# A change to a kernel

A Trainium2 kernel in raw Bass for eight cores. Each change is traced through the code before it is run; then its result is given, and at the end why.

## The reference

~~~python
import numpy as np
import jax
import jax.numpy as jnp
def _softmax(x, axis=-1):
    return jax.nn.softmax(x, axis=axis)
def _gelu(x):
    return jax.nn.gelu(x, approximate=True)
def _silu(x):
    return jax.nn.silu(x)
def _sigmoid(x):
    return jax.nn.sigmoid(x)
def _layernorm(x, axis=-1, eps=1e-05):
    m = jnp.mean(x, axis=axis, keepdims=True)
    v = jnp.var(x, axis=axis, keepdims=True)
    return (x - m) / jnp.sqrt(v + eps)
def _scatter_add(tgt, idx, src, axis=0):
    return tgt.at[idx].add(src)
def _segment_sum(src, seg, n):
    return jax.ops.segment_sum(src, seg, n)
kernel_name = 'mk_seq_preln_d1_jaxref_r4_5c32e5'
def setup_inputs(seed: int=0):
    np.random.seed(seed)
    _w = jnp.asarray
    def _L0_attn_setup():
        import jax, jax.numpy as jnp
        import numpy as np
        B, T, D, C = (4, 2048, 256, 64)
        key = jax.random.key(seed)
        k1, k2, k3 = jax.random.split(key, 3)
        out = jax.random.normal(k1, (B, T, D), jnp.float32)
        W_write = jax.random.normal(k2, (D, D), jnp.float32) / np.float32(np.sqrt(D))
        W_read = jax.random.normal(k3, (D, D), jnp.float32) / np.float32(np.sqrt(D))
        decay = jnp.float32(4.6)
        log_alpha = jnp.log(jnp.float32(0.03))
        return {'out': out, 'W_write': W_write, 'W_read': W_read, 'decay': decay, 'log_alpha': log_alpha}
    _L0_attn_in = _L0_attn_setup()
    def _L0_ffn_setup():
        import jax, jax.numpy as jnp
        import numpy as np
        HID = 256
        INTER = 1024
        RDIM = 128
        HEADS = 4
        NUM_EXPERTS = 4096
        NUM_KEYS = 128
        TOPK = 8
        B, T = (2, 512)
        key = jax.random.key(seed)
        ks = jax.random.split(key, 8)
        s = lambda fan_in: 1.0 / np.sqrt(fan_in)
        return {'hidden_states': jax.random.normal(ks[0], (B, T, HID), jnp.float32), 'Wq': jax.random.normal(ks[1], (HEADS * RDIM, HID), jnp.float32) * s(HID), 'keys': jax.random.normal(ks[2], (HEADS, NUM_KEYS, 2, RDIM // 2), jnp.float32) * s(RDIM // 2), 'down_embed': jax.random.normal(ks[3], (NUM_EXPERTS, HID), jnp.float32) * 0.02, 'up_embed': jax.random.normal(ks[4], (NUM_EXPERTS, HID), jnp.float32) * 0.02, 'Wg': jax.random.normal(ks[5], (INTER, HID), jnp.float32) * s(HID), 'Wu': jax.random.normal(ks[6], (INTER, HID), jnp.float32) * s(HID), 'Wd': jax.random.normal(ks[7], (HID, INTER), jnp.float32) * s(INTER)}
    _L0_ffn_in = _L0_ffn_setup()
    _d = {'L0_attn_out': _L0_attn_in['out'], 'L0_attn_W_write': _L0_attn_in['W_write'], 'L0_attn_W_read': _L0_attn_in['W_read'], 'L0_attn_decay': _L0_attn_in['decay'], 'L0_attn_log_alpha': _L0_attn_in['log_alpha'], 'L0_ffn_Wq': _L0_ffn_in['Wq'], 'L0_ffn_keys': _L0_ffn_in['keys'], 'L0_ffn_down_embed': _L0_ffn_in['down_embed'], 'L0_ffn_up_embed': _L0_ffn_in['up_embed'], 'L0_ffn_Wg': _L0_ffn_in['Wg'], 'L0_ffn_Wu': _L0_ffn_in['Wu'], 'L0_ffn_Wd': _L0_ffn_in['Wd']}
    _x0 = _d['L0_attn_out']
    _d['L0_attn_out'] = jax.random.normal(jax.random.fold_in(jax.random.key(seed), 1), (8, 512, 256), dtype=_x0.dtype)
    del _x0
    return _d
def reference(L0_attn_out, L0_attn_W_write, L0_attn_W_read, L0_attn_decay, L0_attn_log_alpha, L0_ffn_Wq, L0_ffn_keys, L0_ffn_down_embed, L0_ffn_up_embed, L0_ffn_Wg, L0_ffn_Wu, L0_ffn_Wd):
    def _L0_attn_ref(out, W_write, W_read, decay, log_alpha):
        import jax, jax.numpy as jnp
        import numpy as np
        B, T, D, C = (4, 2048, 256, 64)
        Bd, Td, Dd = out.shape
        nC = Td // C
        out32 = out.astype(jnp.float32)
        gamma = jax.nn.sigmoid(decay)
        log_gamma = jnp.log(gamma)
        v = out32 @ W_write.T
        wk = jnp.pad(out32[:, :-1], ((0, 0), (1, 0), (0, 0)))
        rk = out32
        p = jnp.arange(C)
        diffs = jnp.maximum(p[:, None] - 1 - p[None, :], 0)
        causal = (p[:, None] > p[None, :]).astype(jnp.float32)
        M = jnp.exp(diffs * log_gamma) * causal
        dec_inter = gamma ** p
        gw = gamma ** (C - 1 - p)
        gC = gamma ** C
        def chunk(x):
            return x.reshape(Bd, nC, C, Dd).transpose(1, 0, 2, 3)
        rk_c, wk_c, v_c = (chunk(rk), chunk(wk), chunk(v))
        def body(W, xs):
            r, w, vv = xs
            inter = jnp.einsum('bde,bce->bcd', W, r) * dec_inter[None, :, None]
            S = jnp.einsum('bcd,bed->bce', r, w)
            intra = jnp.einsum('bce,bed->bcd', S * M, vv)
            W_new = gC * W + jnp.einsum('bcd,bce->bde', vv * gw[None, :, None], w)
            return (W_new, inter + intra)
        W0 = jnp.zeros((Bd, Dd, Dd), jnp.float32)
        _, reads = jax.lax.scan(body, W0, (rk_c, wk_c, v_c))
        reads = reads.transpose(1, 0, 2, 3).reshape(Bd, Td, Dd)
        alpha = jnp.exp(log_alpha)
        return out + alpha * (reads @ W_read.T).astype(out.dtype)
    def _L0_ffn_ref(hidden_states, Wq, keys, down_embed, up_embed, Wg, Wu, Wd):
        import jax, jax.numpy as jnp
        import numpy as np
        HID = 256
        INTER = 1024
        RDIM = 128
        HEADS = 4
        NUM_EXPERTS = 4096
        NUM_KEYS = 128
        TOPK = 8
        B, T = (2, 512)
        b, t, _ = hidden_states.shape
        q = hidden_states @ Wq.T
        q = q.reshape(b, t, 2, HEADS, RDIM // 2)
        q = jnp.transpose(q, (2, 0, 1, 3, 4))
        sim = jnp.einsum('pbthn,hkpn->pbthk', q, keys)
        sx, ix = jax.lax.top_k(sim[0], TOPK)
        sy, iy = jax.lax.top_k(sim[1], TOPK)
        all_scores = (sx[..., :, None] + sy[..., None, :]).reshape(b, t, HEADS, TOPK * TOPK)
        all_indices = (ix[..., :, None] * NUM_KEYS + iy[..., None, :]).reshape(b, t, HEADS, TOPK * TOPK)
        scores, pk = jax.lax.top_k(all_scores, TOPK)
        indices = jnp.take_along_axis(all_indices, pk, axis=-1)
        down = down_embed[indices]
        up = up_embed[indices]
        w = jnp.einsum('btd,bthkd->bthk', hidden_states, down)
        w = jax.nn.silu(w) * jax.nn.softmax(scores, axis=-1)
        experts_states = jnp.einsum('bthk,bthkd->btd', w, up)
        mlp = jax.nn.silu(hidden_states @ Wg.T) * (hidden_states @ Wu.T) @ Wd.T
        return mlp + experts_states
    x = L0_attn_out
    x = x + _L0_attn_ref(_layernorm(x, axis=-1), L0_attn_W_write, L0_attn_W_read, L0_attn_decay, L0_attn_log_alpha)
    x = x + _L0_ffn_ref(_layernorm(x, axis=-1), L0_ffn_Wq, L0_ffn_keys, L0_ffn_down_embed, L0_ffn_up_embed, L0_ffn_Wg, L0_ffn_Wu, L0_ffn_Wd)
    return x
_drawn_inputs = setup_inputs
def setup_inputs(seed=0):
    import zlib
    import numpy as np
    out = dict(_drawn_inputs(seed))
    spreads = {}
    factors = {'L0_ffn_Wq': 8.0, 'L0_ffn_keys': 8.0, 'L0_ffn_down_embed': 8.0, 'L0_ffn_up_embed': 8.0}
    for name, (base, spread) in spreads.items():
        noise = np.random.default_rng([zlib.crc32(name.encode()), seed]).standard_normal(out[name].shape)
        drawn = base * np.exp(spread * noise) if base else spread * noise
        out[name] = jnp.asarray(drawn.astype(out[name].dtype))
    for name, factor in factors.items():
        out[name] = (out[name] * factor).astype(out[name].dtype)
    return out
~~~

## The kernel

This version passes the check below. Parts that the changes do not touch are left out, as marked.

~~~python
from contextlib import ExitStack
import concourse.bass as bass
from concourse import mybir
ALU = mybir.AluOpType
ACT = mybir.ActivationFunctionType
F32, F16, BF16, I32, U32 = mybir.dt.float32, mybir.dt.float16, mybir.dt.bfloat16, mybir.dt.int32, mybir.dt.uint32
AX_X = mybir.AxisListType.X
NCORES = 8
P = 128
T, D = 512, 256
NQ = T // P
KC = D // P
INTER = 1024
NIC = INTER // P
HEADS, NK, TOPK, HALF = 4, 128, 8, 64
PICKS = HEADS * TOPK
NE = 4096
NI = NE // P
EPS = 1e-5
X_SCALE = 2.0 ** 10
W_SCALE = 2.0 ** 14
P_SCALE = 2.0 ** 12
HALVES = ((0, 0), (0, 1), (1, 0))
EXPONENT = 0x7F800000
PIECE = 1024
NPIECE = 2 * KC * NE // PIECE
NDOWN = NPIECE // 2
BLOCKS = NI // NDOWN
NCHUNK = 4
CHUNK = P // NCHUNK
BUILD = CHUNK // 2
QUARTER = CHUNK // 4
LANES = 4
A_LANES = 2
PER_GROUP = 2 * BUILD * NI
ROW_WORDS = NQ * PER_GROUP // 2
NQUARTER = P // QUARTER
def dense_kernel(nc, x, wwrite, wreadT, scalars, wq, keys, down, up, wg, wu, wd,
                 ident_d, diffs_d, causal_d, iota_d, rank_d, out):
    ctx = ExitStack()
    with ctx:
        def sbuf(name, cols, dt=F32):
            return ctx.enter_context(nc.sbuf_tensor(name, [P, cols], dt))
        sems = {}
        def sem(name):
            if name not in sems:
                sems[name] = ctx.enter_context(nc.semaphore(name))
            return sems[name]
        class Region:
            def __init__(self, whole, start=0):
                self.whole, self.at = whole, start
            def take(self, n, dt=F32):
                words = n if dt in (F32, I32, U32) else n // 2
                v = self.whole[:, self.at:self.at + words]
                self.at += words
                assert self.at <= self.whole.shape[1], self.at
                return v if dt == F32 else v.bitcast(dt)
        embs = sbuf("embs", NPIECE * PIECE)
        raw_emb = embs[:, :]
        parts = embs[:, :].bitcast(F16).rearrange("p (m s c) -> p m s c", m=NPIECE, s=2)
        def down_w(s, k, i):
            at = k * BLOCKS * P + (i % BLOCKS) * P
            return parts[:, i // BLOCKS, s, at:at + P]
        def up_piece(s, m):
            if s == 1:
                return parts[:, NDOWN + m, 0]
            if m < 2:
                return homes[:, m]
            return parts[:, NDOWN + m - 2, 1]
        def up_w(s, i):
            at = (i % BLOCKS) * D
            return up_piece(s, i // BLOCKS)[:, at:at + D]
        a = Region(embs, NDOWN * PIECE)
        xin = a.take(NQ * D).rearrange("p (q d) -> p q d", q=NQ)
# ... lines 75 to 87 left out
        BLOCKS_RAW, BLOCKS_MLP = s.at // T, 20
        e = Region(zone, s.at)
        wq_sb = e.take(4 * D).rearrange("p (g d) -> p g d", g=4)
        keys_sb = e.take(4 * NK).rearrange("p (g k) -> p g k", g=4)
# ... lines 92 to 107 left out
        def a_rows(n, part, g):
            whole = a_sb[:, n].rearrange("p u (s b i r) -> p u s b i r", s=2, b=BUILD // A_LANES, r=A_LANES)
            return whole[:, :, part, g // A_LANES, :, g % A_LANES]
        def b_rows(n, g):
            return b_sb[:, n].rearrange("p (b j r) -> p b j r", b=BUILD // LANES, r=LANES)[:, g // LANES, :, g % LANES]
# ... lines 113 to 119 left out
        P_LATE = s.at
        p_late = [s.take(NI // 2 * QUARTER * NQ).rearrange("p (i t) -> p i t", i=NI // 2) for _ in range(4)]
        NSCALED = 3
        scaled_sb = sbuf("scaled", NSCALED * PIECE)
        scaled = scaled_sb[:, :].rearrange("p (n c) -> p n c", c=PIECE)
        homes = scaled[:, 2].bitcast(F16).rearrange("p (n c) -> p n c", n=2)
        squared = [scaled[:, n].bitcast(BF16) for n in (0, 1, 0, 1, 2, 2, 2)]
        squared += [late[:, P_LATE + n * PIECE:P_LATE + (n + 1) * PIECE].bitcast(BF16) for n in (0, 1, 0)]
        small = sbuf("small", 6104)
        s = Region(small)
        x2s = s.take(2 * KC * T, F16).rearrange("p (s k t) -> p s k t", s=2, k=KC)
        x1 = s.take(NQ * D).rearrange("p (q d) -> p q d", q=NQ)
        p_late += [x1[:, 2 * n:2 * n + 2].rearrange("p q d -> p (q d)").rearrange("p (i t) -> p i t", i=NI // 2) for n in range(2)]
        hit_p = small[:, s.at:s.at + PER_GROUP].bitcast(F16).rearrange("p (n s b i r) -> p n s b i r", n=2, s=2, b=BUILD // A_LANES, r=A_LANES)
        top = s.take(2 * NQ * HEADS * TOPK).rearrange("p (g q h k) -> p g q h k", g=2, q=NQ, h=HEADS)
        topi = s.take(2 * NQ * HEADS * TOPK, U32).rearrange("p (g q h k) -> p g q h k", g=2, q=NQ, h=HEADS)
        comb = s.take(HEADS * 64).rearrange("p (h a b) -> p h a b", h=HEADS, a=TOPK)
        best = s.take(NQ * PICKS).rearrange("p (q h k) -> p q h k", q=NQ, h=HEADS)
        besti = s.take(NQ * PICKS, U32)
        rank_of = s.take(2 * NQ * PICKS, U32).rearrange("p (n c) -> p n c", n=2)
        pick = rank_of.bitcast(F32)
        topf = s.take(2 * NQ * HEADS * TOPK, F16).rearrange("p (m r) -> p m r", r=8)
        past = s.take(NQ * PICKS)
        esub = s.take(NQ * PICKS)
        esum = s.take(NQ * HEADS)
        table = s.take(3 * NQ * PICKS).rearrange("p (n c) -> p n c", n=3)
        tab16 = s.take(4 * P, F16).rearrange("p (n t) -> p n t", n=4)
        hit_i = s.take(BUILD * NI, F16).rearrange("p (b i r) -> p b i r", b=BUILD // A_LANES, r=A_LANES)
        stats = s.take(NQ * 6).rearrange("p (q n) -> p q n", q=NQ)
        mv = s.take(NQ * 2).rearrange("p (q n) -> p q n", q=NQ)
        half_var, std, r0, r1, step, shift = (s.take(NQ) for _ in range(6))
        ident = s.take(P)
        rank = s.take(TOPK)
        scal = s.take(96)
        warm = s.take(P + 512, F16)
        ones = s.take(P)
        iota = warm[:, 0:P * LANES].rearrange("p (j r) -> p j r", r=LANES)
        psum = ctx.enter_context(nc.psum_tensor("psum", [P, 8 * 512], F32))
        def bank(n, count=1):
            return psum[:, 512 * n:512 * (n + count)]
        PAIR = (0, 4, 6, 2)
        SCORE_BANK = (4, 5, 0, 1)
        FOLD_BANK = (6, 7, 0, 1)
        WARM_UP = 25
        LATE_BUILDS = 5
        UP_BANK = (2, 3)
        DOWN_BANK = (6, 3)
        TABLE_BANK = 5
        KEY_SUM_BANK, W_SUM_BANK, TABLE_SUM_BANK = 6, 2, (5, 3)
        Z_BANKS = 3
        def z_bank(i):
            return bank((0, 1, 4 if i < 2 * BLOCKS else 2)[i % Z_BANKS])
        def col(n, k=1):
            return scal[:, n:n + k]
        KF, WG, WU, WD_, DN0, DN, UP, WQ, KEY = range(9)
        mx, mxr, pw, rp, ws = (10 * n for n in range(5))
        SIM_OUT, GATE_IN, H_SCALE, MLP_OUT, Z_IN0, Z_IN, PROB, EXP_OUT = range(50, 58)
        DEC, LA, NEG, POS, NAB, EXPN, LNN, LOGG, ALPHA, EPSILON = range(60, 70)
        SQUARES = 72
        UNUSED = 80
        def weight_parts(m):
            return (kf_s[:, m].rearrange("p k n -> p (k n)"), wgu_s[:, m, 0].rearrange("p k n -> p (k n)"),
                    wgu_s[:, m, 1].rearrange("p k n -> p (k n)"), wd_s[:, m].rearrange("p c d -> p (c d)"))
        LOOK = NDOWN * PIECE // 4
        DOWN_AFTER, TABLES_AFTER = (7, 19), 10
        DOWN_SUM_AFTER, UP_SUM_AFTER = 2, 17
        UP_PIECE_AFTER = (19, 20, 21, 24, 27, 29, 30, 31)
        SCATTER_AFTER = (15, 15, 18, 19, 20, 22, 26, 28)
        SCATTERS_AFTER_UP = (0, 0, 0, 2)
        EXP_AFTER = 6
        H_AFTER = (1, 2)
        DOWN_PIECE_AFTER = (3, 5, 8, 12, 16, 19)
        UP_SQUARES_AFTER = (10, 14)
        KEEP_AFTER = (16, 17, 19, 19, 21, 23)
        EARLY = 6
        ITEMS = [(n // 4, n % 4, range(0, NI // 2)) for n in range(EARLY)]
        ITEMS += [(0, n, range(NI // 2 + h * NI // 4, NI // 2 + (h + 1) * NI // 4)) for h in range(2) for n in range(4)]
        ITEMS += [(1, n, range(0, NI)) for n in (2, 3)] + [(1, n, range(NI // 2, NI)) for n in (0, 1)]
        THIRD, LAST_CUT, WHOLE, ALL_WHOLE = EARLY, EARLY + 4, EARLY + 8, len(ITEMS)
        ITEMS += [(c, e, range(0, NI)) for c in range(2, NCHUNK) for e in range(4)]
        BUILD_AFTER = (ALL_WHOLE - 1, ALL_WHOLE + 1, ALL_WHOLE + 3)
        def g_part(part, k):
            c, e, blocks = ITEMS[k]
            return g_s[:, c % 2, part, blocks[0]:blocks[-1] + 1, e * QUARTER * NQ:(e + 1) * QUARTER * NQ]
        def g_full(k):
            n = len(ITEMS[k][2]) * QUARTER * NQ
            if n < PIECE:
                at = k % 4 * PIECE // 2
                return g32[:, at:at + n].rearrange("p (i t) -> p i t", t=QUARTER * NQ)
            place = k - WHOLE + 2 if k < ALL_WHOLE else (k - ALL_WHOLE) % 4
            whole = g32[:, place * PIECE:(place + 1) * PIECE] if place < 2 else scaled[:, place - 2]
            return whole.rearrange("p (i t) -> p i t", t=QUARTER * NQ)
        def before(k):
            return k - 1 if k == ALL_WHOLE else k - 4
        def g_low_done(engine, k):
            engine.wait_ge(sem("g_lo"), k + 1)
        def g_ready(engine, c, first):
            k = {0: 3, NI // 2: THIRD + 3, 3 * NI // 4: LAST_CUT + 3}[first] if c == 0 else ALL_WHOLE + 4 * c - 5
            engine.wait_ge(sem("g_hi"), k + 1)
            g_low_done(engine, k)
        def g_low(engine, k):
            return engine.tensor_tensor(g_part(1, k), g_full(k), g_part(0, k), ALU.subtract)
        block = ctx.enter_context(nc.Block())
        @block.sync
        def _(sp):
            sp.dma_start(xin[:, 0:2].rearrange("p q d -> p (q d)"), x[:, 0:2 * D]).then_inc(sem("x_in0"), 16)
            sp.dma_start(col(DEC, 2), scalars).then_inc(sem("scal_in"), 16)
            sp.dma_start(ident, ident_d).then_inc(sem("ident_in"), 16)
            for dst, src in ((ww_sb, wwrite), (wr_sb, wreadT)):
                sp.dma_start(dst.rearrange("p k d -> p (k d)"), src).then_inc(sem("mat_in"), 16)
            sp.dma_start(diffs, diffs_d).then_inc(sem("diffs_in"), 16)
            sp.dma_start(wq_sb.rearrange("p g d -> p (g d)"), wq).then_inc(sem("wq_in"), 16)
            sp.dma_start(keys_sb.rearrange("p g k -> p (g k)"), keys).then_inc(sem("key_in"), 16)
            sp.dma_start(causal, causal_d).then_inc(sem("causal_in"), 16)
            sp.dma_start(raw_gu[:, 0:KC * INTER], wg).then_inc(sem("gate_in"), 16)
            sp.dma_start(raw_gu[:, KC * INTER:], wu).then_inc(sem("up_in"), 16)
            sp.dma_start(raw_wd, wd).then_inc(sem("wd_in"), 16)
            for n in range(4):
                sp.dma_start(raw_emb[:, n * LOOK:(n + 1) * LOOK], down[:, n * LOOK:(n + 1) * LOOK]).then_inc(sem(f"dn_in{n}"), 16)
            sp.wait_ge(sem("warmed"), 1)
            for dst, src in ((iota.rearrange("p j r -> p (j r)"), iota_d), (rank, rank_d)):
                sp.dma_start(dst, src).then_inc(sem("const_in"), 16)
            sp.wait_ge(sem("x2_lo"), 2 * KC)
            for n in range(4):
                at = NDOWN * PIECE + n * LOOK
                sp.dma_start(raw_emb[:, at:at + LOOK], up[:, n * LOOK:(n + 1) * LOOK]).then_inc(sem(f"upw_in{n}"), 16)
            sp.wait_ge(sem("gu_full"), NIC)
            for c in range(NCHUNK):
                for q in range(NQ):
                    sp.dma_start(xperm[q:P:NQ, c], x1[c * CHUNK:(c + 1) * CHUNK, q]).then_inc(sem("perm_in"), 16)
            for n in range(NQUARTER // 2):
                sp.wait_ge(sem("rows_built"), n + 1)
                if n < 2:
                    sp.wait_ge(sem("a_zero"), n + 1)
                else:
                    sp.wait_ge(sem("p_full"), 2 * (n - 2) + 2)
                rows = hit_p[:, n % 2].rearrange("p s b i r -> p (s b i r)")
                for u in range(NQ):
                    sp.dma_start(a_sb[u * PICKS:(u + 1) * PICKS, n % 2, u], rows[u * PICKS:(u + 1) * PICKS]).then_inc(sem(f"a_in{n % 2}"), 16)
            for c in range(NCHUNK):
                sp.wait_ge(sem("fin"), c + 1)
                sp.dma_start(out[c * P:(c + 1) * P], xperm[:, c]).then_inc(sem("stored"), 16)
            sp.wait_ge(sem("stored"), 16 * NCHUNK)
        @block.tensor
        def _(pe):
            def three(dst, stat, mov, ks=KC):
                n = 0
                for k in range(ks):
                    for s, m in HALVES:
                        last = pe.matmul(dst, stat(s, k), mov(m, k), start=(n == 0), stop=(n == 3 * ks - 1))
                        n += 1
                return last
# ... lines 272 to 275 left out
            def fold_attention(ec):
                pe.wait_ge(sem("mat_in"), 32)
                for k in range(KC):
                    last = pe.matmul(bank(2)[:, ec * D:(ec + 1) * D], ww_sb[:, k, ec * P:(ec + 1) * P], wr_sb[:, k, :],
                                     start=(k == 0), stop=(k == KC - 1))
                last.then_inc(sem("wc_full"), 1)
# ... lines 282 to 289 left out
            def transposed(dst, src, half, done):
                for q in (2 * half, 2 * half + 1):
                    for kc in range(KC):
                        at = (2 * kc + q % 2) * P
                        last = pe.transpose(dst[:, at:at + P], src[:, q, kc * P:(kc + 1) * P], ident)
                last.then_inc(sem(done), 1)
            pe.wait_ge(sem("ident_in"), 16)
# ... lines 297 to 309 left out
            def summed(dst, src, done):
                pe.matmul(dst, ones, src, start=True, stop=True).then_inc(sem(done), 1)
# ... lines 312 to 330 left out
            def second_transpose(half):
                pe.wait_ge(sem("x2n_first"), half + 1)
                if half == 0:
                    pe.wait_ge(sem("x2n_second"), 1)
                transposed(bank(2 + half), x2n, half, "t2_full")
# ... lines 336 to 400 left out
            def tables():
                pe.wait_ge(sem("indices"), 1)
                pe.wait_ge(sem("probs"), 1)
                for m in range(3):
                    last = pe.transpose(bank(TABLE_BANK)[:, m * P:(m + 1) * P], table[:, m, :], ident)
                last.then_inc(sem("tab_full"), 1)
            def scatter(n):
# ... lines 408 to 413 left out
                else:
                    pe.wait_ge(sem("p_used"), n - 1)
                    if n - 2 < EARLY:
                        pe.wait_ge(sem("p_late"), n - 1)
                for t in range(QUARTER):
# ... lines 419 to 437 left out
            for i in range(NI):
                z(i)
                if i == DOWN_SUM_AFTER:
                    pe.wait_ge(sem("squared"), 1)
                    pe.wait_ge(sem("mlp_free"), 6)
                    summed(bank(TABLE_SUM_BANK[0])[:, 0:1], col(mx + DN), "e_summed")
                if i == UP_SUM_AFTER:
                    pe.wait_ge(sem("upw_squared"), 1)
                    pe.wait_ge(sem("dn_scales"), 2)
                    summed(bank(TABLE_SUM_BANK[1])[:, 0:1], col(mx + UP), "e_summed")
                if i == TABLES_AFTER:
                    tables()
                for n, at in enumerate(SCATTER_AFTER):
                    if i == at:
                        scatter(n)
                if i in DOWN_AFTER:
                    mlp_down(DOWN_AFTER.index(i))
            pe.wait_ge(sem("z_out"), NI - 1)
            scattered = len(SCATTER_AFTER)
            for n in range(NQUARTER):
                c, e = n // 4, n % 4
                up_proj(c, range(e * NI // 4, (e + 1) * NI // 4))
                for _ in range(SCATTERS_AFTER_UP[n] if n < len(SCATTERS_AFTER_UP) else 1):
                    if scattered < NQUARTER:
                        scatter(scattered)
                        scattered += 1
        @block.scalar
        def _(act):
            def copy(dst, src, scale=1.0):
                return act.activation(dst, src, ACT.Copy, scale=scale)
            def load_table(func, n):
                act.activation(col(UNUSED + n), col(EPSILON), func).then_inc(sem("table_loaded"), 1)
            def root_of_variance(norm, n):
                tiles = slice(0, NQ) if norm == "ln1" else slice(2 * n, 2 * n + 2)
                act.wait_ge(sem(norm + "_var"), n + 1)
                act.activation(std[:, tiles], mv[:, tiles, 1], ACT.Sqrt, bias=col(EPSILON)).then_inc(sem(norm + "_std"), 1)
            def normalised(norm, n, dst, src, tiles, done):
                act.wait_ge(sem(norm + "_scale"), n + 1)
                for q in tiles:
                    last = act.activation(dst[:, q], src[:, q], ACT.Identity, bias=shift[:, q:q + 1], scale=r1[:, q:q + 1])
                last.then_inc(sem(done), 1)
# ... lines 479 to 492 left out
            def squares(n, src, into):
                if n >= 2:
                    act.wait_ge(sem("squares"), n)
                act.activation(squared[n][:, 0:src.shape[1]], src, ACT.Square, accum_out=into).then_inc(sem("squares"), 1)
# ... lines 497 to 508 left out
            def kf_hi(n):
                act.wait_ge(sem("kf_full"), n + 1)
                copy(kf_s[:, 0, n // 2, n % 2 * 512:(n % 2 + 1) * 512], bank(FOLD_BANK[n]), col(ws + KF)).then_inc(sem("kf_hi"), 1)
            def x2_hi(half):
                act.wait_ge(sem("t2_full"), half + 1)
                copy(x2s[:, 0].rearrange("p k (t q) -> p k q t", q=NQ)[:, :, 2 * half:2 * half + 2],
                     bank(2 + half).rearrange("p (k q t) -> p k q t", k=KC, q=2), X_SCALE).then_inc(sem("x2_hi"), 1)
            def table_squares(n):
                act.wait_ge(sem(f"dn_in{n}" if n < 4 else f"upw_in{n - 4}"), 16)
                squares(3 + n, raw_emb[:, n * LOOK:(n + 1) * LOOK], col(SQUARES + n) if n else col(mx + DN0))
# ... lines 519 to 531 left out
            def sim_out(q):
                for n in range(2):
                    act.wait_ge(sem("sim_full"), 2 * q + n + 1)
                    copy(sim[:, q, 4 * n:4 * n + 4].rearrange("p g k -> p (g k)"), bank(PAIR[q] + n),
                         col(SIM_OUT)).then_inc(sem("sim_out"), 1)
# ... lines 537 to 542 left out
            def silu_gate(c):
                act.wait_ge(sem("gu_full"), c + 1)
                if c >= 2:
                    act.wait_ge(sem("mlp_free"), c - 1)
                act.activation(gate[:, c % 2], bank(PAIR[c % 4]), ACT.Silu, scale=col(GATE_IN)).then_inc(sem("gate"), 1)
            def h_hi(c):
                act.wait_ge(sem("mlp_free"), c + 1)
                copy(h_s[:, 0, c], h32[:, c % 3]).then_inc(sem("h_hi"), 1)
            def emb_hi(m):
# ... lines 552 to 556 left out
                copy(parts[:, m, 0], scaled[:, m % NSCALED]).then_inc(sem("emb_hi"), 1)
            def up_hi_piece(m):
                if m == 0:
                    act.wait_ge(sem("upw_scales"), 1)
                    act.wait_ge(sem("emb_lo"), NDOWN - 2)
                if m >= 2:
                    act.wait_ge(sem("up_piece_lo"), m - 1)
                at = (NDOWN + m) * PIECE
                copy(up_piece(0, m), raw_emb[:, at:at + PIECE], col(ws + UP)).then_inc(sem("up_piece_hi"), 1)
            def silu_of(i):
                act.wait_ge(sem("z_full"), i + 1)
                act.activation(silu_z[:, i], z_bank(i), ACT.Silu, scale=col(Z_IN0 if i < 2 * BLOCKS else Z_IN)).then_inc(sem("z_out"), 1)
            def keep_late(n):
                act.wait_ge(sem("p_used"), n + 1)
                if n == 4:
                    act.wait_ge(sem("perm_in"), 16 * NCHUNK * NQ)
                copy(p_late[n], bank(4 + 2 * (n % 2), 2).rearrange("p (t i) -> p i t", i=NI)[:, NI // 2:]).then_inc(sem("p_late"), 1)
            def g_hi(k):
                act.wait_ge(sem("g32"), k + 1)
                if k == 0:
                    act.wait_ge(sem("z_full"), NI // 2)
                if k == 4:
                    act.wait_ge(sem("z_full"), 3 * NI // 4)
                if k == WHOLE:
                    act.wait_ge(sem("z_full"), NI)
                if ITEMS[k][0] >= 2:
                    act.wait_ge(sem("up"), ITEMS[k][0] - 1)
                copy(g_part(0, k), g_full(k)).then_inc(sem("g_hi"), 1)
            sim_out(2)
            sim_out(3)
            silu_gate(0)
            act.wait_ge(sem("down_scaled"), 1)
            copy(down_hi, raw_wd).then_inc(sem("down_hi"), 1)
            silu_gate(1)
            emb_hi(0)
            table_squares(1)
            for c in range(2, NIC):
                h_hi(c - 2)
                silu_gate(c)
                if c in (3, 5):
                    table_squares((c + 1) // 2)
                if c == 4:
                    emb_hi(1)
            act.wait_ge(sem("gate_lo"), 1)
            act.wait_ge(sem("up_lo"), 1)
            act.wait_ge(sem("down_lo"), 1)
            for i in range(NI):
                if i == BLOCKS_RAW:
                    act.wait_ge(sem("h_lo"), NIC)
                if i == BLOCKS_MLP:
                    act.wait_ge(sem("down_full"), 2)
                silu_of(i)
                if i == TABLES_AFTER:
                    act.wait_ge(sem("tab_full"), 1)
                    copy(tab16[:, 0:2], bank(TABLE_BANK)[:, 0:2 * P].rearrange("p (n t) -> p n t", n=2)).then_inc(sem("tab_ij"), 1)
                    copy(tab16[:, 2], bank(TABLE_BANK)[:, 2 * P:3 * P], P_SCALE).then_inc(sem("tab_hi"), 1)
                if i in H_AFTER:
                    h_hi(NIC - 2 + H_AFTER.index(i))
                if i in DOWN_PIECE_AFTER:
                    emb_hi(2 + DOWN_PIECE_AFTER.index(i))
                if i == EXP_AFTER:
                    act.wait_ge(sem("esub"), 1)
                    act.activation(esub, esub, ACT.Exp).then_inc(sem("exped"), 1)
                    load_table(ACT.Silu, 4)
                for n, at in enumerate(UP_SQUARES_AFTER):
                    if i == at:
                        table_squares(4 + n)
                if i in UP_PIECE_AFTER:
                    up_hi_piece(UP_PIECE_AFTER.index(i))
                for n, at in enumerate(KEEP_AFTER):
                    if i == at:
                        keep_late(n)
                        g_hi(n)
            for k in range(EARLY, len(ITEMS)):
                g_hi(k)
        @block.vector
        def _(dve):
            def chained(name):
                count = [0]
                def link(ins):
                    count[0] += 1
                    ins.then_inc(sem(name), 1)
                    dve.wait_ge(sem(name), count[0])
                return link
            def split(dst, src, scale, hi):
                return dve.scalar_tensor_tensor(dst, src, scale, hi, ALU.mult, ALU.subtract)
            def step_past():
                dve.sem_inc(sem("dve_steps"), 1)
            def moments(src, tiles):
                for q in tiles:
                    last = dve.bn_stats(stats[:, q], src[:, q])
                return last
            def variances(norm, left):
                step_past()
                for q in left:
                    last = dve.bn_aggr(mv[:, q], stats[:, q])
                last.then_inc(sem(norm + "_var"), 1)
            def norm_scale(norm, n, tiles, link):
                part = slice(tiles[0], tiles[-1] + 1)
                dve.wait_ge(sem(norm + "_var"), n + 1)
                link(dve.tensor_scalar(half_var[:, part], mv[:, part, 1], EPS, -0.5, ALU.add, ALU.mult))
                dve.wait_ge(sem(norm + "_std"), n + 1)
                link(dve.reciprocal(r0[:, part], std[:, part]))
                link(dve.tensor_tensor(step[:, part], r0[:, part], r0[:, part], ALU.mult))
                link(dve.tensor_tensor(step[:, part], step[:, part], half_var[:, part], ALU.mult))
                link(dve.scalar_tensor_tensor(r1[:, part], step[:, part], 1.5, r0[:, part], ALU.add, ALU.mult))
                dve.scalar_tensor_tensor(shift[:, part], mv[:, part, 0], -1.0, r1[:, part], ALU.mult, ALU.mult).then_inc(sem(norm + "_scale"), 1)
            def normalise(dst, src, tiles, done):
                for q in tiles:
                    last = dve.tensor_scalar(dst[:, q], src[:, q], mv[:, q, 0:1], r1[:, q:q + 1], ALU.subtract, ALU.mult)
                last.then_inc(sem(done), 1)
            def largest(n, v, done):
                dve.tensor_reduce(col(n), v, AX_X, ALU.max, apply_absolute_value=True).then_inc(sem(done), 1)
# ... lines 670 to 678 left out
            def root_scales(first, n, link, total):
                for run in root_scale_steps(first, n, total):
                    link(run())
            def log_gamma():
                dve.wait_ge(sem("ln_scal"), 1)
                dve.scalar_tensor_tensor(col(LOGG), col(POS), -1.0, col(LNN), ALU.mult, ALU.subtract).then_inc(sem("log_gamma"), 1)
# ... lines 685 to 688 left out
            def aggregate(q):
                return dve.bn_aggr(mv[:, q], stats[:, q])
# ... lines 691 to 710 left out
            def masked(s):
                dve.wait_ge(sem("s_full"), s + 1)
                dve.tensor_tensor(att[s], bank(SCORE_BANK[s])[:, 0:T - P * s], decay_tab[:, 0:T - P * s], ALU.mult).then_inc(sem("att"), 1)
# ... lines 714 to 742 left out
            KF_ORDER = (0, 2, 1, 3)
            def kf_low(n):
                at = slice(n % 2 * 512, (n % 2 + 1) * 512)
                dve.wait_ge(sem("kf_hi"), KF_ORDER.index(n) + 1)
                split(kf_s[:, 1, n // 2, at], bank(FOLD_BANK[n]), col(ws + KF), kf_s[:, 0, n // 2, at]).then_inc(sem("kf_lo"), 1)
            def x2_low(half):
                dve.wait_ge(sem("x2_hi"), half + 1)
                for k in range(KC):
                    hi, lo = (x2s[:, m, k].rearrange("p (t q) -> p q t", q=NQ)[:, 2 * half:2 * half + 2] for m in range(2))
                    split(lo, bank(2 + half)[:, 2 * k * P:2 * (k + 1) * P].rearrange("p (q t) -> p q t", q=2), X_SCALE,
                          hi).then_inc(sem("x2_lo"), 1)
            dve.wait_ge(sem("xsum"), 1)
            def after_attention(n):
                dve.wait_ge(sem("r_full"), n + 1)
                dve.tensor_tensor(x1[:, 2 * n:2 * n + 2].rearrange("p q d -> p (q d)"), bank(4 + n),
                                  xin[:, 2 * n:2 * n + 2].rearrange("p q d -> p (q d)"), ALU.add).then_inc(sem("x1"), 1)
                dve.wait_ge(sem("x1"), n + 1)
# ... lines 760 to 799 left out
            def top8_pairs(q):
                dve.wait_ge(sem("top_chain"), 4 * q + 1)
                step_past()
                for g in range(8):
                    last = dve.max_index(topi[:, g // 4, q, g % 4], top[:, g // 4, q, g % 4], sim[:, q, g])
                last.then_inc(sem("top_chain"), 1)
# ... lines 806 to 852 left out
            def softmax():
# ... lines 854 to 858 left out
                dve.tensor_tensor(table[:, 2, :].rearrange("p (g k) -> p g k", k=8), e3,
                                  esum.unsqueeze(2).to_broadcast([P, NQ * HEADS, 8]), ALU.mult).then_inc(sem("probs"), 1)
            def add_mlp(half):
                dve.wait_ge(sem("down_full"), half + 1)
                dve.wait_ge(sem("perm_in"), 16 * NCHUNK * NQ)
                for n in (2 * half, 2 * half + 1):
                    last = dve.scalar_tensor_tensor(xperm[:, n], bank(DOWN_BANK[half])[:, (n % 2) * D:(n % 2 + 1) * D], col(MLP_OUT),
                                                    xperm[:, n], ALU.mult, ALU.add)
                last.then_inc(sem("x1_mlp"), 1)
            def build(n):
                t0 = BUILD * n
                if n == 0:
                    dve.wait_ge(sem("tab_ij"), 1)
                else:
                    dve.wait_ge(sem("rows_built"), n)
                if n >= 2:
                    dve.wait_ge(sem(f"a_in{n % 2}"), 16 * NQ * (n // 2))
                def by_token(m, lanes, count):
                    part = tab16[:, m, t0:t0 + BUILD].rearrange("p (b r) -> p b r", r=lanes)
                    return part.unsqueeze(2).to_broadcast([P, BUILD // lanes, count, lanes])
                def counted(lanes, count):
                    return iota[:, 0:count, 0:lanes].unsqueeze(1).to_broadcast([P, BUILD // lanes, count, lanes])
                dve.tensor_tensor(hit_i, counted(A_LANES, NI), by_token(0, A_LANES, NI), ALU.is_equal).then_inc(sem("build_chain"), 1)
                if n == 0:
                    dve.wait_ge(sem("tab_lo"), 1)
                dve.wait_ge(sem("build_chain"), n + 1)
                for part in range(2):
                    last = dve.tensor_tensor(hit_p[:, n % 2, part], hit_i, by_token(2 + part, A_LANES, NI), ALU.mult)
                last.then_inc(sem("rows_built"), 1)
                if n >= 2:
                    dve.wait_ge(sem("p_full"), 2 * (n - 2) + 2)
                dve.tensor_tensor(b_sb[:, n % 2].rearrange("p (b j r) -> p b j r", b=BUILD // LANES, r=LANES), counted(LANES, P),
                                  by_token(1, LANES, P), ALU.is_equal).then_inc(sem("b_built"), 1)
            def product(k):
                c, e, blocks = ITEMS[k]
                n = 4 * c + e
                here = slice(blocks[0], blocks[-1] + 1)
                from_psum = blocks[0] == 0
                if from_psum:
                    dve.wait_ge(sem("p_full"), n + 1)
                else:
                    dve.wait_ge(sem("p_late"), n + 1)
                if k == 0:
                    dve.wait_ge(sem("z_out"), NI // 2)
                if k == THIRD:
                    dve.wait_ge(sem("z_out"), 3 * NI // 4)
                if k == LAST_CUT:
                    dve.wait_ge(sem("z_out"), NI)
                if k == WHOLE:
                    dve.wait_ge(sem("emb_lo"), NDOWN)
                if before(k) >= 0:
                    dve.wait_ge(sem("g_hi"), before(k) + 1)
                    g_low_done(dve, before(k))
                t0 = (c * CHUNK + e * QUARTER) * NQ
                probs = (bank(4 + 2 * (n % 2), 2).rearrange("p (t i) -> p i t", i=NI)[:, here] if from_psum else
                         p_late[n][:, blocks[0] - NI // 2:blocks[-1] + 1 - NI // 2])
                dve.scalar_tensor_tensor(g_full(k), probs, col(PROB), silu_z[:, here, t0:t0 + QUARTER * NQ],
                                         ALU.mult, ALU.mult).then_inc(sem("g32"), 1)
                if from_psum:
                    dve.wait_ge(sem("g32"), k + 1)
                    dve.sem_inc(sem("p_used"), 1)
            def g_lo(k):
                dve.wait_ge(sem("g_hi"), k + 1)
                g_low(dve, k).then_inc(sem("g_lo"), 1)
            def up_lo_piece(m):
                dve.wait_ge(sem("up_piece_hi"), m + 1)
                at = (NDOWN + m) * PIECE
                split(up_piece(1, m), raw_emb[:, at:at + PIECE], col(ws + UP), up_piece(0, m)).then_inc(sem("up_piece_lo"), 1)
            def finish(c):
                dve.wait_ge(sem("up"), c + 1)
                if c == 0:
                    dve.wait_ge(sem("x1_mlp"), 2)
                dve.scalar_tensor_tensor(xperm[:, c], bank(UP_BANK[c % 2])[:, 0:D], col(EXP_OUT), xperm[:, c],
                                         ALU.mult, ALU.add).then_inc(sem("fin"), 1)
            dve.wait_ge(sem("gate_hi"), 1)
            split(gate_lo, raw_gu[:, 0:KC * INTER], col(ws + WG), gate_hi).then_inc(sem("gate_lo"), 1)
            dve.wait_ge(sem("up_hi"), 1)
            split(up_lo, raw_up, col(ws + WU), up_hi).then_inc(sem("up_lo"), 1)
            top8_halves(0)
            dve.tensor_scalar(raw_wd, raw_wd, col(ws + WD_), None, ALU.mult).then_inc(sem("down_scaled"), 1)
            top8_pairs(0)
            top8_best(0)
            hidden(0)
            top8_halves(1)
            hidden(1)
            top8_pairs(1)
            hidden(2)
            top8_best(1)
            hidden(3)
            top8_halves(2)
            hidden(4)
            hidden(5)
            top8_pairs(2)
            dve.wait_ge(sem("squares"), 7)
            dve.tensor_copy(col(SQUARES), col(mx + DN0)).then_inc(sem("first_quarter"), 1)
            dve.wait_ge(sem("first_quarter"), 1)
            dve.tensor_reduce(col(mx + DN), col(SQUARES, 4), AX_X, ALU.add).then_inc(sem("squared"), 1)
            hidden(6)
            top8_best(2)
            hidden(7)
            top8_halves(3)
            link = chained("dn_chain")
            dve.wait_ge(sem("e_summed"), 1)
            root_scales(DN, 1, link, bank(TABLE_SUM_BANK[0])[:, 0:1])
            link(dve.tensor_scalar(col(Z_IN), col(pw + DN), 1.0 / (X_SCALE * W_SCALE), None, ALU.mult))
            link(dve.tensor_scalar(col(PROB), col(rp + DN), 16 / P_SCALE, None, ALU.mult))
            dve.sem_inc(sem("dn_scales"), 1)
            top8_pairs(3)
            top8_best(3)
            ranks()
            select()
            softmax()
            indices()
            def largest_of_up(n):
                dve.wait_ge(sem(f"upw_in{n}"), 16)
                largest(SQUARES + 4 + n, raw_emb[:, NDOWN * PIECE + n * LOOK:NDOWN * PIECE + (n + 1) * LOOK], "up_largest")
            largest_of_up(3)
            dve.wait_ge(sem("tab_hi"), 1)
            split(tab16[:, 3], bank(TABLE_BANK)[:, 2 * P:3 * P], P_SCALE, tab16[:, 2]).then_inc(sem("tab_lo"), 1)
            build(0)
            link = chained("w2_chain")
            link(dve.tensor_tensor(col(MLP_OUT), col(pw + WG), col(pw + WU), ALU.mult))
            link(dve.scalar_tensor_tensor(col(MLP_OUT), col(MLP_OUT), 8 / W_SCALE, col(pw + WD_), ALU.mult, ALU.mult))
            add_mlp(0)
            build(1)
            largest_of_up(2)
            dve.wait_ge(sem("up_largest"), 2)
            dve.tensor_tensor(col(SQUARES + 6, 2), col(SQUARES + 6, 2), col(SQUARES + 6, 2), ALU.mult).then_inc(sem("up_largest"), 1)
            dve.wait_ge(sem("up_largest"), 3)
            dve.wait_ge(sem("squares"), 9)
            dve.tensor_reduce(col(mx + UP), col(SQUARES + 4, 4), AX_X, ALU.add).then_inc(sem("upw_squared"), 1)
            build(2)
            product(0)
            product(1)
            link = chained("upw_chain")
            dve.wait_ge(sem("e_summed"), 2)
            root_scales(UP, 1, link, bank(TABLE_SUM_BANK[1])[:, 0:1])
            link(dve.tensor_scalar(col(EXP_OUT), col(pw + DN), 1.0 / 16, None, ALU.mult))
            link(dve.scalar_tensor_tensor(col(EXP_OUT), col(EXP_OUT), 1.0 / W_SCALE, col(pw + UP), ALU.mult, ALU.mult))
            dve.sem_inc(sem("upw_scales"), 1)
            product(2)
            g_lo(0)
            product(3)
            g_lo(1)
            build(3)
            up_lo_piece(0)
            up_lo_piece(1)
            g_lo(2)
            product(4)
            g_lo(3)
            product(5)
            add_mlp(1)
            up_lo_piece(2)
            build(4)
            up_lo_piece(3)
            g_lo(4)
            g_lo(5)
            up_lo_piece(4)
            up_lo_piece(5)
            product(6)
            product(7)
            product(8)
            product(9)
            g_lo(6)
            g_lo(7)
            up_lo_piece(6)
            g_lo(8)
            g_lo(9)
            up_lo_piece(7)
            for k in range(LAST_CUT, len(ITEMS)):
                product(k)
                if k not in (LAST_CUT, ALL_WHOLE):
                    g_lo(k - 1)
                if k == ALL_WHOLE - 1:
                    g_lo(k)
                if k in BUILD_AFTER:
                    build(LATE_BUILDS + BUILD_AFTER.index(k))
                if k in (ALL_WHOLE + 1, ALL_WHOLE + 5):
                    finish(ITEMS[k][0] - 2)
            g_lo(len(ITEMS) - 1)
            finish(NCHUNK - 2)
            finish(NCHUNK - 1)
        @block.gpsimd
        def _(pool):
            pool.wait_ge(sem("xhat_first"), 1)
            pool.wait_ge(sem("xhat_second"), 1)
            pool.tensor_tensor(xin, xin, xhat, ALU.add).then_inc(sem("xsum"), 1)
            pool.wait_ge(sem("causal_in"), 16)
            pool.wait_ge(sem("decay_exp"), 1)
            pool.tensor_tensor(decay_tab[:, 0:P], decay_tab[:, 0:P], causal, ALU.mult).then_inc(sem("decay_tab"), 1)
            kf_hi, gate_hi, up_hi, down_hi = weight_parts(0)
            kf_lo, gate_lo, up_lo, down_lo = weight_parts(1)
            pool.wait_ge(sem("down_hi"), 1)
            pool.tensor_tensor(down_lo, raw_wd, down_hi, ALU.subtract).then_inc(sem("down_lo"), 1)
            def emb_lo(m):
                pool.wait_ge(sem("emb_hi"), m + 1)
                pool.tensor_tensor(parts[:, m, 1], scaled[:, m % NSCALED], parts[:, m, 0], ALU.subtract).then_inc(sem("emb_lo"), 1)
            def h_lo(c):
                pool.wait_ge(sem("h_hi"), c + 1)
                pool.tensor_tensor(h_s[:, 1, c], h32[:, c % 3], h_s[:, 0, c], ALU.subtract).then_inc(sem("h_lo"), 1)
            def zero_rows(n):
                pool.wait_ge(sem("sim_full") if n == 0 else sem("topped"), 8 if n == 0 else 2)
                pool.memset(one_hot[:, n * ROW_WORDS:(n + 1) * ROW_WORDS], 0.0).then_inc(sem("a_zero"), 1)
            emb_lo(0)
            for c in range(NIC):
                h_lo(c)
                if c == 0:
                    zero_rows(0)
                if c == 2:
                    emb_lo(1)
                if c == 4:
                    zero_rows(1)
            emb_lo(2)
            pool.wait_ge(sem("indices"), 1)
            for m in range(3, NDOWN):
                emb_lo(m)
def kernel(L0_attn_out, L0_attn_W_write, L0_attn_W_read, L0_attn_decay, L0_attn_log_alpha, L0_ffn_Wq,
           L0_ffn_keys, L0_ffn_down_embed, L0_ffn_up_embed, L0_ffn_Wg, L0_ffn_Wu, L0_ffn_Wd):
    import numpy as np
# ... lines 1078 to 1080 left out
    def rows128(w):
        w = np.asarray(w)
        return np.ascontiguousarray(w.reshape(-1, 128, w.shape[1]).transpose(1, 0, 2).reshape(128, -1))
    def two_halves(w):
        return np.ascontiguousarray(w.reshape(2, 4, HALF, -1).transpose(0, 2, 1, 3).reshape(2 * HALF, -1))
    def one(v):
        return np.ascontiguousarray(np.broadcast_to(np.asarray(v).reshape(1, 1), (128, 1)))
# ... lines 1088 to 1108 left out
    arrays, args = {}, [nc.dram_tensor("in_x", [P, NQ * D], F32, kind="ExternalInput").ap()]
    for name, arr in shared:
        arrays[f"in_{name}"] = arr
        args.append(nc.dram_tensor(f"in_{name}", arr.shape, mb.dt.from_np(arr.dtype), kind="ExternalInput").ap())
    args.append(nc.dram_tensor("out_0", [T, D], F32, kind="ExternalOutput").ap())
# ... lines 1114 to 1119 left out
~~~

## The check

Each version is built for the chip and then run in the instruction-level simulator with its race detector on. The run must end, and the outputs must be finite and agree with the reference within bounds. A version can fail by a data race, a semaphore race, a deadlock, NaN or inf, wrong values, a read of memory that it has not written, or a refusal by the build. The simulator fills memory that was never written with NaN and refuses most reads of bytes that still belong to an earlier tile. The race detector takes semaphore waits and drains, with what follows from them, as order. Queue order serves between TensorE's matmuls and transposes, except in the row-tile case below; on another engine it does not order a compute instruction's write after an earlier compute instruction's read, whatever the distance. It also counts as data races, when nothing orders them, two engines on one PSUM bank and 32-partition quadrant, reads included; two matmuls from different row tiles of one tiling mode into one bank and quadrant; and two Pool instructions in which different Q7 cores both read or both write the same 16 partitions, the cores being counted from each operand's start partition. A wait on an engine's compute instruction covers its earlier compute instructions. Most reads of SBUF or PSUM bytes last written under another tensor's name are refused, padding included.

## Change 1, to the kernel above

~~~diff
--- before.py
+++ after.py
@@ -182,22 +182,24 @@
                     wgu_s[:, m, 1].rearrange("p k n -> p (k n)"), wd_s[:, m].rearrange("p c d -> p (c d)"))
         LOOK = NDOWN * PIECE // 4
         DOWN_AFTER, TABLES_AFTER = (7, 19), 10
-        DOWN_SUM_AFTER, UP_SUM_AFTER = 2, 17
-        UP_PIECE_AFTER = (19, 20, 21, 24, 27, 29, 30, 31)
-        SCATTER_AFTER = (15, 15, 18, 19, 20, 22, 26, 28)
-        SCATTERS_AFTER_UP = (0, 0, 0, 2)
+        DOWN_SUM_AFTER, UP_SUM_AFTER = 2, 18
+        UP_PIECE_AFTER = (19, 19, 21, 22, 24, 26, 28, 29)
+        SCATTER_AFTER = (15, 15, 17, 18, 20, 21, 25, 27)
+        SCATTERS_AFTER_UP = (0, 1, 1, 0)
+        THIRD_AFTER = 28
         EXP_AFTER = 6
         H_AFTER = (1, 2)
-        DOWN_PIECE_AFTER = (3, 5, 8, 12, 16, 19)
-        UP_SQUARES_AFTER = (10, 14)
+        DOWN_PIECE_AFTER = (3, 5, 8, 18, 19, 21)
+        UP_SQUARES_AFTER = (10, 15)
         KEEP_AFTER = (16, 17, 19, 19, 21, 23)
         EARLY = 6
         ITEMS = [(n // 4, n % 4, range(0, NI // 2)) for n in range(EARLY)]
-        ITEMS += [(0, n, range(NI // 2 + h * NI // 4, NI // 2 + (h + 1) * NI // 4)) for h in range(2) for n in range(4)]
-        ITEMS += [(1, n, range(0, NI)) for n in (2, 3)] + [(1, n, range(NI // 2, NI)) for n in (0, 1)]
-        THIRD, LAST_CUT, WHOLE, ALL_WHOLE = EARLY, EARLY + 4, EARLY + 8, len(ITEMS)
+        ITEMS += [(0, n, range(NI // 2, 3 * NI // 4)) for n in range(4)]
+        ITEMS += [(1, n, range(0, NI)) for n in (2, 3)]
+        ITEMS += [(0, n, range(3 * NI // 4, NI)) for n in range(4)]
+        ITEMS += [(1, n, range(NI // 2, NI)) for n in (0, 1)]
+        THIRD, WHOLE, LAST_CUT, ALL_WHOLE = EARLY, EARLY + 4, EARLY + 6, len(ITEMS)
         ITEMS += [(c, e, range(0, NI)) for c in range(2, NCHUNK) for e in range(4)]
-        BUILD_AFTER = (ALL_WHOLE - 1, ALL_WHOLE + 1, ALL_WHOLE + 3)
         def g_part(part, k):
             c, e, blocks = ITEMS[k]
             return g_s[:, c % 2, part, blocks[0]:blocks[-1] + 1, e * QUARTER * NQ:(e + 1) * QUARTER * NQ]
@@ -627,7 +629,10 @@
                     if i == at:
                         keep_late(n)
                         g_hi(n)
-            for k in range(EARLY, len(ITEMS)):
+                if i == THIRD_AFTER:
+                    for k in range(THIRD, WHOLE):
+                        g_hi(k)
+            for k in range(WHOLE, len(ITEMS)):
                 g_hi(k)
         @block.vector
         def _(dve):
@@ -902,9 +907,8 @@
                     dve.wait_ge(sem("z_out"), NI // 2)
                 if k == THIRD:
                     dve.wait_ge(sem("z_out"), 3 * NI // 4)
-                if k == LAST_CUT:
+                if k == WHOLE:
                     dve.wait_ge(sem("z_out"), NI)
-                if k == WHOLE:
                     dve.wait_ge(sem("emb_lo"), NDOWN)
                 if before(k) >= 0:
                     dve.wait_ge(sem("g_hi"), before(k) + 1)
@@ -981,61 +985,83 @@
             link(dve.scalar_tensor_tensor(col(MLP_OUT), col(MLP_OUT), 8 / W_SCALE, col(pw + WD_), ALU.mult, ALU.mult))
             add_mlp(0)
             build(1)
+            product(0)
+            product(1)
             largest_of_up(2)
             dve.wait_ge(sem("up_largest"), 2)
             dve.tensor_tensor(col(SQUARES + 6, 2), col(SQUARES + 6, 2), col(SQUARES + 6, 2), ALU.mult).then_inc(sem("up_largest"), 1)
             dve.wait_ge(sem("up_largest"), 3)
             dve.wait_ge(sem("squares"), 9)
             dve.tensor_reduce(col(mx + UP), col(SQUARES + 4, 4), AX_X, ALU.add).then_inc(sem("upw_squared"), 1)
-            build(2)
-            product(0)
-            product(1)
+            product(2)
+            g_lo(0)
             link = chained("upw_chain")
             dve.wait_ge(sem("e_summed"), 2)
             root_scales(UP, 1, link, bank(TABLE_SUM_BANK[1])[:, 0:1])
             link(dve.tensor_scalar(col(EXP_OUT), col(pw + DN), 1.0 / 16, None, ALU.mult))
             link(dve.scalar_tensor_tensor(col(EXP_OUT), col(EXP_OUT), 1.0 / W_SCALE, col(pw + UP), ALU.mult, ALU.mult))
             dve.sem_inc(sem("upw_scales"), 1)
-            product(2)
-            g_lo(0)
             product(3)
             g_lo(1)
+            build(2)
             build(3)
             up_lo_piece(0)
-            up_lo_piece(1)
             g_lo(2)
             product(4)
             g_lo(3)
+            up_lo_piece(1)
+            add_mlp(1)
             product(5)
-            add_mlp(1)
             up_lo_piece(2)
             build(4)
+            g_lo(4)
             up_lo_piece(3)
-            g_lo(4)
+            for k in range(THIRD, WHOLE):
+                product(k)
             g_lo(5)
             up_lo_piece(4)
             up_lo_piece(5)
-            product(6)
-            product(7)
-            product(8)
-            product(9)
-            g_lo(6)
-            g_lo(7)
+            build(5)
+            for k in range(THIRD, WHOLE):
+                g_lo(k)
+            product(10)
+            product(11)
             up_lo_piece(6)
-            g_lo(8)
-            g_lo(9)
             up_lo_piece(7)
-            for k in range(LAST_CUT, len(ITEMS)):
-                product(k)
-                if k not in (LAST_CUT, ALL_WHOLE):
-                    g_lo(k - 1)
-                if k == ALL_WHOLE - 1:
-                    g_lo(k)
-                if k in BUILD_AFTER:
-                    build(LATE_BUILDS + BUILD_AFTER.index(k))
-                if k in (ALL_WHOLE + 1, ALL_WHOLE + 5):
-                    finish(ITEMS[k][0] - 2)
-            g_lo(len(ITEMS) - 1)
+            product(12)
+            product(13)
+            g_lo(10)
+            g_lo(12 - 1)
+            g_lo(12)
+            product(14)
+            g_lo(13)
+            product(15)
+            g_lo(14)
+            product(16)
+            g_lo(15)
+            product(17)
+            g_lo(16)
+            g_lo(17)
+            product(18)
+            product(19)
+            g_lo(18)
+            build(6)
+            finish(0)
+            product(20)
+            g_lo(19)
+            product(21)
+            g_lo(20)
+            build(7)
+            product(22)
+            g_lo(21)
+            product(23)
+            g_lo(22)
+            finish(1)
+            product(24)
+            g_lo(23)
+            product(25)
+            g_lo(24)
+            g_lo(25)
             finish(NCHUNK - 2)
             finish(NCHUNK - 1)
         @block.gpsimd
~~~

### Trace

1. Hunks in order.
 a) Constants: `UP_SUM_AFTER` 17→18; `UP_PIECE_AFTER`, `SCATTER_AFTER`, `SCATTERS_AFTER_UP`, `DOWN_PIECE_AFTER` and `UP_SQUARES_AFTER` shift; `THIRD_AFTER = 28` is new.
 b) `ITEMS` is reordered, so `WHOLE, LAST_CUT` change; `BUILD_AFTER` goes. This touches g32 and `scaled` slots and the semaphores g32, g_hi, g_lo.
 c) Scalar: `g_hi` of `range(THIRD, WHOLE)` runs at i == 28, then from `WHOLE` on.
 d) `product`: the waits for z_out 32 and emb_lo 8 both sit at `k == WHOLE`.
 e) Vector: the sequence of `product`, `g_lo`, `build`, `up_lo_piece`, `add_mlp` and `finish` is rewritten.

2. Numbers. NI = 32, NQ = 4, QUARTER = 8, PIECE = 1024, NDOWN = 8. The items are now: 0–5 early halves (blocks 0–15); 6–9 chunk 0, blocks 16–23; 10–11 chunk 1, entries 2 and 3, whole; 12–15 chunk 0, blocks 24–31; 16–17 chunk 1, entries 0 and 1, blocks 16–31; 18–25 whole. So THIRD = 6, WHOLE = 10, LAST_CUT = 12, ALL_WHOLE = 18.

3. Slots in `g_full`. A half item is 16·32 = 512 words and a quarter item 256, both below 1024, so they go to `g32` at `k % 4 * 512`. Items 10 and 11 take place 2 and 3, which are `scaled[:, 0]` and `scaled[:, 1]`. From 18 on the places cycle 0–3. Is each previous user covered by `before(k)`? Item 12 uses slot 0, last used by 8 = before(12). Item 14 uses slot 2, last used by 6, and before(14) = 10 covers it by count. Item 18 takes slots 0–1, last used by 16 and 17; before(18) = 17. Item 19 takes slots 2–3, last used by 14 and 15; before(19) = 15. Item 20 uses `scaled[:, 0]`, last used by 10; before(20) = 16. The distances hold.

4. `g_ready` for chunk 0 at block 24 asks for `LAST_CUT + 3` = 15, so counts of 16, matching items 12–15. At block 16 it asks for 10, matching items 6–9. For chunk 1 it asks for item 18 + 4 − 5 = 17, matching the end of the chunk 1 items. Consistent, provided g_hi and g_lo complete in index order.

5. Scalar order. DOWN pieces: emb_hi(5) at i = 18, (6) at 19, (7) at 21. `up_hi_piece(0)` at 19 waits for emb_lo ≥ 6, which is m = 0…5; emb_hi(5) was issued at 18, and Pool's loop `for m in range(3, NDOWN)` answers it. z uses piece i // 4: piece 5 at z(20), 6 at z(24), 7 at z(28), all later than their copies. The body of `emb_hi` is partly left out. No cycle shows in the printed lines.

6. Scalar scratch. `table_squares(5)` moved to i = 15 and writes `squared[8]`, in `late` over p_late[2] and [3]; `keep_late(2)` writes there at i = 19. Is that ordered? `keep_late(2)` waits for p_used ≥ 3, from product(2), which on Vector stands after `dve.wait_ge(sem("squares"), 9)`. `squares(8)` itself waits for squares ≥ 8, which orders `keep_late(0)` and (1) after `squared[7]`. Those waits close it.

7. Vector, first part. `product(0)` and `product(1)` now precede `upw_squared`. They need p_full 1 and 2, from scatters 0 and 1 at i = 15, and z_out 16; the UP sum on TensorE comes later, at i = 18. `product(2)` needs p_full 3 from scatter(2) at i = 17, which waits for p_used ≥ 1 and p_late ≥ 1; `keep_late(0)` at Scalar i = 16 supplies the latter. `g_lo(0)` needs `g_hi(0)`, also i = 16. Then e_summed 2 comes at i = 18 and `product(3)` needs scatter(3) at i = 18, which waits for p_late 2 (Scalar i = 17). No cycle so far. The waits inside `scatter` before its `else` are left out.

8. Vector, middle. `build(2)` waits for p_full 2 and a_in0 = 64; `build(3)` for p_full 4. Both are reachable. `product(4)` has before(4) = 0, and `g_lo(0)` is already issued. `product(5)` has before(5) = 1, and `g_lo(1)` is already issued. `add_mlp(1)` waits for down_full 2, from `mlp_down(1)` at i = 19; its body is left out.

9. Now the THIRD loop. The new Vector text reads: `build(4)`, `g_lo(4)`, `up_lo_piece(3)`, `for k in range(THIRD, WHOLE): product(k)`, and then `g_lo(5)`. Issued g_lo calls up to the loop: 0, 1, 2, 3, 4, so the semaphore g_lo can reach 5. Do the four products fit that?
 - k = 6: before = 2, waits for g_hi ≥ 3, g_lo ≥ 3. Met. Also p_late ≥ 1 and z_out ≥ 24, which Scalar reaches at i = 23.
 - k = 7: before = 3, g_lo ≥ 4. Met.
 - k = 8: before = 4, g_hi ≥ 5, g_lo ≥ 5. Met by `g_lo(4)`.
 - k = 9: before = 9 − 4 = 5, so g_hi ≥ 6 and `g_low_done(dve, 5)`, that is `engine.wait_ge(sem("g_lo"), k + 1)` with k = 5: g_lo ≥ 6.
 The sixth increment is `g_low(dve, 5).then_inc(sem("g_lo"), 1)`, which stands after the loop on the same engine.

10. Can another engine supply the sixth increment? Pool's block is printed in full and contains `emb_lo`, `h_lo`, `zero_rows` and no `g_low`. Sync has only DMAs. In the printed lines the only increment of g_lo is inside Vector's `g_lo(k)`. The counts also exclude a stray one: `g_ready` expects exactly k + 1 after item k, and Vector calls `g_lo` once for each of the 26 items. Vector's wait blocks its own stream, so the instruction behind it never issues. In the earlier text `g_lo(4)` and `g_lo(5)` both preceded `product(6)`, so the same wait was met.

11. Is the wait redundant, so that it might not be reached? Item 9 and item 5 share slot 1 (words 512–767 of `g32`), and the condition `before(k) >= 0` is true, so the wait is emitted. Nothing guards it.

12. What stalls behind it: Scalar at i = 28 runs `g_hi(6)` to `g_hi(8)`, then waits for g32 ≥ 10 from `product(9)`, which never runs. `g_ready` for block 16 wants g_hi ≥ 10, and `finish` is never reached, so sync hangs on fin ≥ 1.

13. Remaining places, briefly. After the loop: product(14) needs g_lo ≥ 11 with `g_lo(10)` issued; product(18) needs 18 with `g_lo(17)` issued; product(22) needs 19 with `g_lo(18)` issued; product(25) needs 22 with `g_lo(21)` issued. These are in order. `up_hi_piece(2)` overwrites half of raw up piece 0 after `up_piece_lo` ≥ 1, which is ordered.

14. Weighing. The self-wait in `product(9)` is certain on every schedule, and the steps before it showed no unordered access in the printed lines. The forecast is a hang: Vector waits for g_lo ≥ 6 with 5 reachable.

Verdict before the run: it deadlocks (chance of passing: 2 in 100).

### Result

The version produced NaN or inf.

~~~text
NonfiniteError: scaled has 2042 nan elements, 1.55792236328125%
~~~

## Trying a fix

The message's percentage gives 2042 / 0.0155792 = 131072 elements, 128 × 1024: the F16 view `homes[:, 1]` of `scaled[:, 2]`. `UP_PIECE_AFTER` now holds 19 twice, and `UP_PIECE_AFTER.index(i)` gives 0 for both, so `up_hi_piece(1)` is never called. `up_hi_piece(2)` raises `up_piece_hi` to 2, and `up_lo_piece(1)` reads stale F32 words as F16. Random low halves give about 65536 / 32 = 2048 nonfinite values, near 2042. Each position in the tuple must make one call, as `enumerate` does; this keeps the chosen schedule. No other `.index(i)` tuple repeats a value. Step 9 holds as a second fault: `product(9)` waits for `g_lo` 6 ahead of `g_lo(5)`, so `g_lo(5)` must precede the loop.

~~~diff
--- before.py
+++ after.py
@@ -624,6 +624,7 @@
                     if i == at:
                         table_squares(4 + n)
-                if i in UP_PIECE_AFTER:
-                    up_hi_piece(UP_PIECE_AFTER.index(i))
+                for m, at in enumerate(UP_PIECE_AFTER):
+                    if i == at:
+                        up_hi_piece(m)
                 for n, at in enumerate(KEEP_AFTER):
                     if i == at:
@@ -1017,7 +1018,7 @@
             g_lo(4)
             up_lo_piece(3)
+            g_lo(5)
             for k in range(THIRD, WHOLE):
                 product(k)
-            g_lo(5)
             up_lo_piece(4)
             up_lo_piece(5)
~~~

Both `homes` halves are written at i = 19, and `up_piece_hi` reaches 8 in piece order. `g_lo(5)` needs only `g_hi(5)` at i = 23, which `product(5)` feeds, so the sixth `g_lo` count precedes `product(9)`. Later counts of `p_full`, `p_used`, `g_hi` and `g_lo` close when recounted. The remaining risk is a left-out wait in `emb_hi`, `scatter`, `mlp_down` or `up_proj`; a pass is likely. Chance of passing: 85 in 100.

The patched version passed the check.

The run confirms that the patched version passes: with both copies issued at i = 19 the NaN is gone, and no hang shows with `g_lo(5)` ahead of the loop. Neither hunk was run alone, so the hang is shown by the code only; nothing was run on a chip. The patch cures both faults. `product(6)` to `product(9)` now stand behind `g_lo(5)`, as they did in the kernel before the change. `DOWN_PIECE_AFTER` still uses `.index(i)`, harmless while its entries differ.

## Why change 1 failed

The rule comes from the code: `tuple.index` returns the first match, and `up_piece_hi` counts copies without naming the piece. Before the change the eight entries of `UP_PIECE_AFTER` were distinct, which protected the same loop.

The second rule: an engine that waits for a count cannot supply it from an instruction behind that wait. Before the change `g_lo(4)` and `g_lo(5)` both preceded `product(6)`. By the code a chip is harmed too: piece 1 has no high part there either, and later waits cannot be met.

The trace in hindsight. Step 5 went wrong. It checked `up_hi_piece(0)` at 19 and moved on, assuming one call per entry of `UP_PIECE_AFTER`; step 1 recorded only that the tuple shifts. The doubled 19 beside `.index(i)` showed the loss, and `SCATTER_AFTER` and `KEEP_AFTER`, which repeat values, are walked with `enumerate`.

Counting would also have shown it: seven copies are issued, yet `up_lo_piece(7)` waits for `up_piece_hi` ≥ 8. Step 13 missed that wait as well.

The hang in steps 9 to 11 follows from the code, but the first run did not reach it, because `up_lo_piece(1)` stands earlier on Vector; step 14 ranked the later fault first. The patched version does not have it. Step 12 named the wrong stops behind that hang. Scalar at i = 28 calls `up_hi_piece(6)` before the new `g_hi` loop, and that call waits for `up_piece_lo` ≥ 5, from `up_lo_piece(4)`, which stands behind `product(9)`. Sync stops at `rows_built` ≥ 6, from `build(5)` behind the same product, before any wait on `fin`.

To carry over. When a change edits a schedule tuple, check whether its loop uses `in` with `.index` or `enumerate`, and count the calls issued against the largest count awaited. A counting semaphore can be satisfied by a later piece when an earlier one was dropped.
